# A change to a kernel

A Trainium2 kernel in Tile for eight cores. Each change is traced through the code before it is run; then its result is given, and at the end why.

## The inputs

From the reference program:

~~~python
kernel_name = 'mk_conv_preact_d4_conv_nchw8_2fc29a'
~~~

The reference program's inputs, by name, type and shape, before any split over the cores:

~~~text
x: bfloat16 [8192, 8, 16, 16]
L0_conv_core0: bfloat16 [1, 8, 8, 8]
L0_conv_core1: bfloat16 [8, 16, 16, 8]
L0_conv_core2: bfloat16 [8, 16, 16, 1]
L0_conv_bias: bfloat16 [8, 16, 16]
L1_conv_lin_w: bfloat16 [8, 8, 9]
L1_conv_lin_b: bfloat16 [8, 8]
L1_conv_gamma: bfloat16 [8]
L1_conv_beta: bfloat16 [8]
L2_conv_weight: bfloat16 [8, 8, 3, 3]
L2_conv_bias: bfloat16 [8]
L3_conv_weight: bfloat16 [8, 8, 3, 3]
L3_conv_bias: bfloat16 [8]
~~~

## The kernel

This version passes the check below.

~~~python
import numpy as np
import concourse.bass as bass
from concourse import mybir
from concourse.libnrt import get_dma_mask_from_physical, logical_to_physical_core_id, PhysicalAddress
BF = mybir.dt.bfloat16
F16 = mybir.dt.float16
F32 = mybir.dt.float32
ALU = mybir.AluOpType
AF = mybir.ActivationFunctionType
AX = mybir.AxisListType
ET = mybir.EngineType
PSUM = bass.MemoryType.PSUM
MAGIC = 12582912.0
SHIFT = 1536.0
EPS = 1e-5
GROUPS = [list(range(8))]
NB = 1024
CHUNKS = [(0, 128), (128, 128), (256, 256), (512, 256), (768, 128), (896, 128)]
TILES3 = [(128 * i, 128) for i in range(8)]
SPLIT3 = [4, 2, 2, 2, 2, 2, 2, 2]
SLOTS = 3
CHUNKS2 = [(0, 128), (128, 256), (384, 256), (640, 256), (896, 128)]
CB = 256
def input_shard_spec():
    return {"x": (("core_a", "core_b", "hbm"), None, None, None)}
def _consts():
    p = np.arange(128)
    ident = np.eye(128, dtype=np.float32)
    h = p % 16
    ho = np.arange(16)
    m = np.zeros((128, 3, 16), np.float32)
    m3 = np.zeros((128, 3, 16), np.float32)
    for dy in range(3):
        m[:, dy, :] = (h[:, None] == ho[None, :] + dy - 1)
        src = np.clip(ho + dy - 1, 0, 15)
        m3[:, dy, :] = (h[:, None] == src[None, :])
    oneh = (p[:, None] // 16 == np.arange(8)[None, :]).astype(np.float32)
    m1 = (p[:, None] % 16 == np.arange(16)[None, :]).astype(np.float32)
    gind = (p[:, None] // 32 == np.arange(4)[None, :]).astype(np.float32) / 512.0
    q1 = (p[:, None] // 8 % 4 == np.arange(4)[None, :]).astype(np.float32)
    chind = oneh / 128.0
    exp = np.zeros((128, 128), np.float32)
    exp[:8, :] = oneh.T
    r2e = np.zeros((128, 128), np.float32)
    r2e[:8, :] = (p[None, :] % 8 == np.arange(8)[:, None])
    def pack(cols):
        off, o = [], 0
        for c in cols:
            off.append((o, o + c.shape[1]))
            o += c.shape[1]
        return np.ascontiguousarray(np.concatenate(cols, axis=1).astype(np.float32)), off
    return pack([ident, gind, exp, r2e, m1, q1]), pack([ident, m.reshape(128, 48), m3.reshape(128, 48), chind, exp])
def kernel(tc, ins, outs):
    nc = tc.nc
    ins = {k: t[tuple(slice(None) for _ in t.shape)] for k, t in ins.items()}
    out = outs[0].rearrange("b c h w -> b (c h w)")
    x = ins["x"].rearrange("b c h w -> b (c h w)")
    v, s, pe, g, sp = nc.vector, nc.scalar, nc.tensor, nc.gpsimd, nc.sync
    (cbd, boff), (cfd, off) = _consts()
    cbdram = nc.inline_tensor(cbd.astype(mybir.dt.np(BF)), name="constb")
    cdram = nc.inline_tensor(cfd, name="consts")
    from contextlib import ExitStack
    with ExitStack() as es:
        cst = es.enter_context(tc.tile_pool(name="cst", bufs=1))
        keep = es.enter_context(tc.tile_pool(name="keep", bufs=1))
        small = es.enter_context(tc.tile_pool(name="small", bufs=3))
        psM = es.enter_context(tc.tile_pool(name="psM", bufs=8, space=PSUM))
        def bank(dt=F32):
            return psM.tile([128, 512 if dt == F32 else 1024], dt, name="psm")
        sbank = bank
        xt = keep.tile([128, 16, NB], BF, name="xt")
        mrs = keep.tile([128, 2, NB], BF, name="mrs")
        bnst = keep.tile([128, 32, 6], F32, name="bnst")
        epsc = keep.tile([128, 1], F32, name="epsc")
        v.memset(epsc[:], EPS)
        onesr = keep.tile([1, 128], F32, name="onesr")
        v.memset(onesr[:], 1.0)
        c1536 = keep.tile([128, 1], F16, name="c1536")
        v.memset(c1536[:], SHIFT)
        cmax = keep.tile([128, len(CHUNKS2)], F32, name="cmax")
        ph1 = ExitStack()
        wp = ph1.enter_context(tc.tile_pool(name="wp", bufs=1))
        xp = ph1.enter_context(tc.tile_pool(name="xp", bufs=3))
        ck = ph1.enter_context(tc.tile_pool(name="ck", bufs=2))
        sqp = ph1.enter_context(tc.tile_pool(name="sqp", bufs=2))
        W = wp.tile([128, 16, 16, 128], BF, name="W")
        su = ExitStack()
        p0 = su.enter_context(tc.tile_pool(name="p0", bufs=1))
        xbs = {}
        def load_x(t):
            xb = xp.tile([128, 2048], BF, name="xb")
            sp.dma_start(out=xb[:], in_=x[128 * t:128 * t + 128, :])
            xbs[t] = xb
        c0 = p0.tile([64, 8], BF, name="c0")
        s.dma_start(out=c0[:], in_=ins["L0_conv_core0"].rearrange("a n m r -> (a n m) r"))
        load_x(0)
        cb = cst.tile([128, cbd.shape[1]], BF, name="cb")
        s.dma_start(out=cb[:], in_=cbdram[:, :])
        G1r = p0.tile([128, 16, 8], BF, name="G1r")
        for r1 in range(8):
            (s, sp, g)[r1 % 3].dma_start(out=G1r[16 * r1:16 * r1 + 16],
                                         in_=ins["L0_conv_core1"][r1].rearrange("n m r -> m n r"))
        c2 = p0.tile([8, 256], BF, name="c2")
        s.dma_start(out=c2[:], in_=ins["L0_conv_core2"].rearrange("r n m a -> r (n m a)"))
        warm = small.tile([128, 1], F32, name="warm")
        s.activation(warm[:], epsc[:], AF.Abs_reciprocal_sqrt)
        load_x(1)
        b0b = p0.tile([128, 16], BF, name="b0b")
        s.dma_start(out=b0b[:], in_=ins["L0_conv_bias"].rearrange("a b c -> (a b) c"))
        load_x(2)
        cf = cst.tile([128, cfd.shape[1]], F32, name="cf")
        sp.dma_start(out=cf[:], in_=cdram[:, :])
        wsm = cst.tile([8, 3, 72], BF, name="wsm")
        sp.dma_start(out=wsm[:, 0, :], in_=ins["L1_conv_lin_w"].rearrange("i o k -> i (o k)"))
        for j, nm in ((1, "L2_conv_weight"), (2, "L3_conv_weight")):
            sp.dma_start(out=wsm[:, j, :].rearrange("i (o k) -> i o k", o=8),
                         in_=ins[nm].rearrange("o i a b -> i o (a b)"))
        wfull = p0.tile([128, 2, 576], BF, name="wfull")
        for j, nm in ((0, "L2_conv_weight"), (1, "L3_conv_weight")):
            sp.dma_start(out=wfull[:, j, :],
                         in_=ins[nm].rearrange("o i a b -> (o i a b)").unsqueeze(0).to_broadcast([128, 576]))
        lb = p0.tile([8, 8], BF, name="lb")
        sp.dma_start(out=lb[:], in_=ins["L1_conv_lin_b"].rearrange("i o -> o i"))
        smc = p0.tile([8, 4], BF, name="smc")
        for j, nm in enumerate(("L1_conv_gamma", "L1_conv_beta", "L2_conv_bias")):
            sp.dma_start(out=smc[:, j:j + 1], in_=ins[nm].unsqueeze(1))
        b3s = p0.tile([1, 8], BF, name="b3s")
        sp.dma_start(out=b3s[:], in_=ins["L3_conv_bias"].unsqueeze(0))
        def cv(i):
            return cf[:, off[i][0]:off[i][1]]
        def cbv(i, n=128):
            return cb[0:n, boff[i][0]:boff[i][1]]
        ident, gind, expb, exr, m1m, q1m = cbv(0), cbv(1), cbv(2, 8), cbv(3, 8), cbv(4), cbv(5)
        identf, M1v, M3v, chind = cv(0), cv(1), cv(2), cv(3)
        expf = cf[0:8, off[4][0]:off[4][1]]
        b0 = cst.tile([128, 16], F32, name="b0")
        b3row = cst.tile([1, 512], BF, name="b3row")
        onesb = cst.tile([1, 128], BF, name="onesb")
        v.memset(onesb[:], 1.0)
        def spread(ms, j, src, rs, nt, m=128):
            d = ms[0:m, 0:nt, j, :].rearrange("p t (g k) -> p t g k", g=4)
            src = src.unsqueeze(3).to_broadcast([m, nt, 4, 32])
            if rs:
                s.activation(d, src, AF.Abs_reciprocal_sqrt)
            else:
                v.tensor_copy(d, src)
        def bcast_stats(ms, dst, nt, m=128):
            ps = sbank()
            psv = ps[:, 0:2 * m * nt].rearrange("p (a b) -> p a b", a=2)
            for t in range(nt):
                for j in range(2):
                    pe.matmul(psv[:, j, m * t:m * t + m], lhsT=ms[0:m, t, j, :],
                              rhs=ident[0:m, 0:m], start=True, stop=True)
            s.copy(dst, psv)
        def stats(xch, sqch, ms, nt, m=128):
            ps_ = sbank()
            ps = ps_[0:m, 0:nt * 8].rearrange("p (t j k) -> p t j k", t=nt, j=2)
            for t in range(nt):
                for j, src in enumerate((xch, sqch)):
                    for w in range(16):
                        pe.matmul(ps[:, t, j, :], lhsT=src[:, w, m * t:m * t + m], rhs=gind,
                                  start=(w == 0), stop=(w == 15))
            m2 = small.tile([128, 2, 4], F32, name="m2")[0:m, 0:nt]
            s.activation(m2, ps[:, :, 0, :], AF.Square)
            vv = small.tile([128, 2, 4], F32, name="vv")[0:m, 0:nt]
            v.scalar_tensor_tensor(vv, ps[:, :, 1, :], EPS, m2, ALU.add, ALU.subtract)
            v.tensor_scalar(vv, vv, EPS, None, ALU.max)
            spread(ms, 1, vv, True, nt, m)
            spread(ms, 0, ps[:, :, 0, :], False, nt, m)
        def norm_half(dst, src, mean, rstd, k, parts=2, e=v):
            wl = 16 // parts
            w = slice(wl * k, wl * k + wl)
            n = src.shape[2]
            e.tensor_tensor(dst[:, w], src[:, w], mean.unsqueeze(1).to_broadcast([128, wl, n]), ALU.subtract)
            v.tensor_tensor(dst[:, w], dst[:, w], rstd.unsqueeze(1).to_broadcast([128, wl, n]), ALU.mult)
        def conv_group(L, src, n, j, evict):
            wn = 512 // n
            ps = bank()
            psv = ps[:].rearrange("p (a b) -> p a b", a=wn)
            w0, w1 = wn * j, wn * j + wn
            pe.matmul(psv, lhsT=L[:, 1, :], rhs=src[:, w0:w1, :], start=True, stop=False)
            a = max(w0, 1)
            pe.matmul(psv[:, a - w0:, :], lhsT=L[:, 0, :], rhs=src[:, a - 1:w1 - 1, :], start=False, stop=False)
            b = min(w1, 15)
            pe.matmul(psv[:, 0:b - w0, :], lhsT=L[:, 2, :], rhs=src[:, w0 + 1:b + 1, :], start=False, stop=True)
            evict(w0, wn, psv, ps)
        c0x = p0.tile([64, 8, 16], BF, name="c0x")
        Am = p0.tile([128, 64, 16], BF, name="Am")
        G01 = p0.tile([128, 8, 128], BF, name="G01")
        G2r = p0.tile([128, 256], BF, name="G2r")
        Bq = p0.tile([128, 256, 4], BF, name="Bq")
        def tt_setup():
            v.tensor_copy(c0x[:], c0[:].unsqueeze(2).to_broadcast([64, 8, 16]))
            psg = bank()
            pe.matmul(psg[:, 0:64], lhsT=c0x[:].rearrange("p a b -> p (a b)"), rhs=ident[0:64, 0:64], start=True, stop=True)
            for half in range(2):
                hs_ = slice(32 * half, 32 * half + 32)
                v.tensor_tensor(Am[:, hs_, :], psg[:, hs_].unsqueeze(2).to_broadcast([128, 32, 16]),
                                m1m.unsqueeze(1).to_broadcast([128, 32, 16]), ALU.mult)
            ps2 = bank()
            pe.matmul(ps2[:, 0:256], lhsT=exr, rhs=c2[:], start=True, stop=True)
            s.copy(G2r[:], ps2[:, 0:256])
            for half in range(2):
                ps = bank()
                pe.matmul(ps[:], lhsT=G1r[:].rearrange("p a b -> p (a b)"),
                          rhs=Am[:, 32 * half:32 * half + 32, :].rearrange("p a b -> p (a b)"), start=True, stop=True)
                s.copy(G01[:, 4 * half:4 * half + 4, :].rearrange("p a b -> p (a b)"), ps[:])
            for a, b in ((0, 64), (64, 256)):
                g.tensor_tensor(Bq[:, a:b], G2r[:, a:b].unsqueeze(2).to_broadcast([128, b - a, 4]),
                                q1m.unsqueeze(1).to_broadcast([128, b - a, 4]), ALU.mult)
        def build_w(n2p, nh):
            pss = [bank() for _ in range(4)]
            for k in range(4):
                for qd in range(4):
                    r = slice(32 * qd, 32 * qd + 32)
                    pe.matmul(pss[qd][:, 128 * k:128 * k + 128], lhsT=G01[r, 4 * nh + k, :],
                              rhs=Bq[r, 32 * n2p:32 * n2p + 32, :].rearrange("p a b -> p (a b)"), start=True, stop=True)
            for qd in range(4):
                dst = W[:, 2 * n2p:2 * n2p + 2, :, 64 * nh:64 * nh + 64].rearrange(
                    "p a m (k q n) -> p k (a m) q n", k=4, q=4)[:, :, :, qd, :]
                src = pss[qd][:].rearrange("p (k m n) -> p k m n", k=4, m=32)
                (s.copy, v.tensor_copy, s.copy, s.copy, s.copy, v.tensor_copy, s.copy, s.copy)[
                    4 * nh + qd](dst, src)
        xns, st_, hs, sqs = {}, {}, {}, {}
        def chunk_tile(d, pool, c, nm):
            b, n = CHUNKS[c]
            if n == 128 and b % 256 == 128:
                d[c] = (d[c - 1][0], 128)
            else:
                d[c] = (pool.tile([128, 16, CB], BF, name=nm), 0)
        def part(d, c):
            t, o = d[c]
            return t[:, :, o:o + CHUNKS[c][1]]
        def prep_load(c):
            b, n = CHUNKS[c]
            for t in range(n // 128):
                if b // 128 + t not in xbs:
                    load_x(b // 128 + t)
        def prep_stats(c, t):
            b, n = CHUNKS[c]
            if t == 0:
                st_[c] = (small.tile([128, 2, 4, 2], F32, name="mv"), small.tile([128, 2, 2, 128], BF, name="ms0"))
            mv, ms0 = st_[c]
            xb = xbs[b // 128 + t]
            st6 = small.tile([128, 4, 6], F32, name="st6")
            for gi in range(4):
                v.bn_stats(st6[:, gi, :], xb[:, 512 * gi:512 * gi + 512])
            for gi in range(4):
                v.bn_aggr(mv[:, t, gi, :], st6[:, gi, :])
            if t == n // 128 - 1:
                nt = n // 128
                v.tensor_scalar(mv[:, 0:nt, :, 1], mv[:, 0:nt, :, 1], EPS, None, ALU.add)
                spread(ms0[:], 1, mv[:, 0:nt, :, 1], True, nt)
                spread(ms0[:], 0, mv[:, 0:nt, :, 0], False, nt)
        def prep_tr(c, t, wq):
            b, n = CHUNKS[c]
            xb = xbs[b // 128 + t]
            xbv = xb[:].rearrange("p (k w) -> p w k", w=16)
            pt = bank(BF)
            for k in range(8):
                pe.transpose(pt[:, 128 * k:128 * k + 128], xbv[:, 8 * wq + k, :], ident)
            s.copy(xt[:, 8 * wq:8 * wq + 8, b + 128 * t:b + 128 * t + 128], pt[:].rearrange("p (a b) -> p a b", a=8))
        def prep_bc(c):
            n = CHUNKS[c][1]
            bst = small.tile([128, 2, CB], BF, name="bst")
            bcast_stats(st_[c][1][:], bst[:, :, 0:n], n // 128)
            st_[c] = bst
            chunk_tile(xns, ck, c, "xn")
        def prep_norm(c, k, parts=4):
            b, n = CHUNKS[c]
            bst = st_[c]
            norm_half(part(xns, c), xt[:, :, b:b + n], bst[:, 0, 0:n], bst[:, 1, 0:n], k, parts,
                      g if c == 2 else v)
        def l0(c, n2):
            b, n = CHUNKS[c]
            cs = slice(b, b + n)
            if n2 == 0:
                chunk_tile(sqs, sqp, c, "sq")
            xn, sq = part(xns, c), part(sqs, c)
            ps = bank()
            for m2 in range(16):
                pe.matmul(ps[:, 0:n], lhsT=W[:, n2, m2, :], rhs=xn[:, m2, :], start=(m2 == 0), stop=(m2 == 15))
            v.scalar_tensor_tensor(xt[:, n2, cs], ps[:, 0:n], b0[:, n2:n2 + 1], xt[:, n2, cs], ALU.add, ALU.add)
            s.activation(sq[:, n2, :], xt[:, n2, cs], AF.Square)
        def post_stats(c):
            b, n = CHUNKS[c]
            ms = small.tile([128, 2, 2, 128], BF, name="ms")
            stats(xt[:, :, b:b + n], part(sqs, c), ms[:], n // 128)
            hs[c] = ms
        def post_bc(c):
            b, n = CHUNKS[c]
            bst = small.tile([128, 2, CB], BF, name="bst")
            bcast_stats(hs[c][:], bst[:, :, 0:n], n // 128)
            hs[c] = bst
        def post_norm(c, k, parts=4):
            b, n = CHUNKS[c]
            bst = hs[c]
            norm_half(part(sqs, c), xt[:, :, b:b + n], bst[:, 0, 0:n], bst[:, 1, 0:n], k, parts)
        bnc = [0]
        def post_conv(c, j):
            b, n = CHUNKS[c]
            def ev1(w0, wn, psv, ps):
                v.bn_stats(bnst[:, bnc[0], :], ps[:])
                bnc[0] += 1
                s.activation(y1[:, w0:w0 + wn, b:b + n], psv, AF.Identity, bias=colb[:, 0:1])
            conv_group(L1, part(sqs, c), n, j, ev1)
        L1 = cst.tile([128, 3, 128], BF, name="L1")
        L2 = cst.tile([128, 3, 128], F16, name="L2")
        L3 = cst.tile([128, 3, 128], BF, name="L3")
        colb = cst.tile([128, 2], F32, name="colb")
        gb = cst.tile([8, 2], F32, name="gb")
        swt = cst.tile([128, 2], F32, name="swt")
        ssum = cst.tile([128, 3], F32, name="ssum")
        def conv_weights():
            v.tensor_copy(gb[:], smc[:, 0:2])
            v.tensor_copy(b3row[:].rearrange("p (w o h) -> p w o h", w=4, o=8),
                          b3s[:].unsqueeze(1).unsqueeze(3).to_broadcast([1, 4, 8, 16]))
            smf = small.tile([8, 2], F32, name="smf")
            v.tensor_reduce(smf[:, 0:1], lb[:], AX.X, ALU.add)
            v.tensor_copy(smf[:, 1:2], smc[:, 2:3])
            ps = sbank()
            pe.matmul(ps[:, 0:216], lhsT=expb, rhs=wsm[:].rearrange("p a b -> p (a b)"), start=True, stop=True)
            wrep = p0.tile([128, 3, 72], F32, name="wrep")
            v.tensor_copy(wrep[:].rearrange("p a b -> p (a b)"), ps[:, 0:216])
            ps = sbank()
            pe.matmul(ps[:, 0:2], lhsT=expf, rhs=smf[:], start=True, stop=True)
            v.tensor_copy(colb[:], ps[:, 0:2])
            v.tensor_reduce(swt[:, 1:2], wfull[:, 0, :], AX.X, ALU.max, apply_absolute_value=True)
            v.reciprocal(swt[:, 0:1], swt[:, 1:2])
            v.tensor_scalar(swt[:, 0:1], swt[:, 0:1], 127.0, None, ALU.mult)
            v.tensor_scalar(wrep[:, 1, :], wrep[:, 1, :], swt[:, 0:1], None, ALU.mult)
            v.tensor_scalar(wrep[:, 1, :], wrep[:, 1, :], MAGIC, MAGIC, ALU.add, ALU.subtract)
            v.tensor_scalar(wrep[:, 1, :], wrep[:, 1, :], 127.0, -127.0, ALU.min, ALU.max)
            mw = small.tile([128, 8], F32, name="mw")
            v.tensor_reduce(mw[:], wfull[:, 1, :].rearrange("p (o k) -> p o k", o=8), AX.X, ALU.add, apply_absolute_value=True)
            v.tensor_scalar(mw[:], mw[:], 1.0 / 72.0, None, ALU.mult)
            s.activation(wrep[:, 2, :], wrep[:, 2, :], AF.Sign)
            v.tensor_tensor(wrep[:, 2, :].rearrange("p (o k) -> p o k", o=8),
                            wrep[:, 2, :].rearrange("p (o k) -> p o k", o=8),
                            mw[:].unsqueeze(2).to_broadcast([128, 8, 9]), ALU.mult)
            for j, (L, M) in enumerate(((L1, M1v), (L2, M1v), (L3, M3v))):
                wr = wrep[:, j, :].rearrange("p (o y x) -> p y x o", o=8, y=3, x=3)
                tm = []
                for dy in range(3):
                    t = p0.tile([128, 3, 8, 16], F32, name="tm%d" % dy)
                    g.tensor_tensor(t[:], wr[:, dy].unsqueeze(3).to_broadcast([128, 3, 8, 16]),
                                    M[:, dy * 16:(dy + 1) * 16].unsqueeze(1).unsqueeze(1).to_broadcast([128, 3, 8, 16]),
                                    ALU.mult)
                    tm.append(t)
                g.tensor_tensor(tm[0][:], tm[0][:], tm[1][:], ALU.add)
                g.tensor_tensor(L[:].rearrange("p x (o h) -> p x o h", o=8), tm[0][:], tm[2][:], ALU.add)
        def col_sums():
            ps = sbank()
            for j, dxs in enumerate(((0, 1, 2), (1, 2), (0, 1))):
                for k, dx in enumerate(dxs):
                    pe.matmul(ps[:, j:j + 1], lhsT=L2[:, dx, :], rhs=c1536[:], start=(k == 0), stop=(k == len(dxs) - 1))
            v.tensor_copy(ssum[:], ps[:, 0:3])
        def run(plan, k):
            for f, *a in plan.get(k, ()):
                f(*a)
        def add(plan, k, *fa):
            plan.setdefault(k, []).append(fa)
        def prep_plan(plan, c):
            nt = CHUNKS[c][1] // 128
            add(plan, 0, prep_load, c)
            for t in range(nt):
                add(plan, 1 + t, prep_stats, c, t)
                for wq in range(2):
                    add(plan, 4 + 2 * t + wq, prep_tr, c, t, wq)
            add(plan, 9, prep_bc, c)
            for k in range(4):
                add(plan, 11 + k, prep_norm, c, k)
        def post_plan(plan, c, late=False):
            add(plan, 0, post_stats, c)
            add(plan, 3, post_bc, c)
            for k in range(4):
                add(plan, 3 + k, post_norm, c, k)
            ng = 16 * CHUNKS[c][1] // 512
            for j in range(ng):
                add(plan, 16 if late else 7 + j * 4 // ng, post_conv, c, j)
        tt_setup()
        prep_stats(0, 0)
        prep_tr(0, 0, 0)
        prep_tr(0, 0, 1)
        prep_bc(0)
        for nh in range(2):
            build_w(0, nh)
        v.tensor_copy(b0[:], b0b[:])
        for k in range(4):
            prep_norm(0, k)
        for nh in range(2):
            build_w(1, nh)
        pa, pb = {}, {}
        add(pa, 0, prep_stats, 1, 0)
        add(pa, 1, prep_tr, 1, 0, 0)
        add(pa, 2, prep_tr, 1, 0, 1)
        add(pa, 3, prep_bc, 1)
        for k in range(4):
            add(pa, 4 + k // 2, prep_norm, 1, k)
        prep_plan(pb, 2)
        add(pb, 3, conv_weights)
        order = [(0, k) for k in range(6)]
        na, nb = 6, 0
        while nb < 16:
            k = min(4 if nb < 8 else 3, na - nb)
            order += [(1, nb + j) for j in range(k)]
            nb += k
            k = min(2, 16 - na)
            order += [(0, na + j) for j in range(k)]
            na += k
        built = 2
        for c, n2 in order:
            l0(c, n2)
            run(pa if c == 0 else pb, n2)
            if c == 0 and n2 % 2 == 1 and built < 8:
                build_w(built, 0)
                build_w(built, 1)
                built += 1
        su.close()
        yp = ph1.enter_context(tc.tile_pool(name="yp", bufs=1))
        y1 = yp.tile([128, 16, NB], BF, name="y1")
        last = len(CHUNKS) - 1
        for c in range(2, last + 1):
            plan = {}
            if c == 2:
                post_plan(plan, 0)
            post_plan(plan, c - 1, c == last)
            if c < last:
                prep_plan(plan, c + 1)
            for n2 in range(16):
                l0(c, n2)
                run(plan, n2)
        end = {}
        post_plan(end, last)
        run(end, 0)
        run(plan, 16)
        for k in range(1, 16):
            run(end, k)
        col_sums()
        bmv = small.tile([128, 2], F32, name="bmv")
        v.bn_aggr(bmv[:], bnst[:].rearrange("p a b -> p (a b)"))
        b2 = small.tile([128, 2], F32, name="b2")
        v.tensor_scalar(b2[:, 0:1], bmv[:, 0:1], colb[:, 0:1], -1.0, ALU.add, ALU.mult)
        v.scalar_tensor_tensor(b2[:, 1:2], b2[:, 0:1], b2[:, 0:1], bmv[:, 1:2], ALU.mult, ALU.add)
        ps = sbank()
        pe.matmul(ps[0:8, 0:2], lhsT=chind, rhs=b2[:], start=True, stop=True)
        bnl = keep.tile([8, 2], F32, name="bnl")
        bng = keep.tile([8, 8, 2], F32, name="bng")
        v.tensor_copy(bnl[:], ps[0:8, 0:2])
        with tc.collective(replica_groups=GROUPS, shared_outs=[bng[:]], sems=1) as cc:
            (rs,) = cc.sems
            inc = cc.remote_dma_broadcast_einops(bng[:], bnl[:], remote_sem=rs, repeat="R p f -> S p R f")
            cc.wait_inc(rs, inc, acquire=[bng[:]])
        bnm = small.tile([8, 2], F32, name="bnm")
        v.tensor_reduce(bnm[:], bng[:].rearrange("p r f -> p f r"), AX.X, ALU.add)
        bv = small.tile([8, 2], F32, name="bv")
        v.scalar_tensor_tensor(bv[:, 0:1], bnm[:, 0:1], bnm[:, 0:1], bnm[:, 1:2], ALU.mult, ALU.subtract)
        v.tensor_scalar(bv[:, 0:1], bv[:, 0:1], -1.0, 0.0, ALU.mult, ALU.max)
        s.activation(bv[:, 1:2], bv[:, 0:1], AF.Abs_reciprocal_sqrt, bias=epsc[0:8, :])
        sst = small.tile([8, 2], F32, name="sst")
        v.tensor_tensor(sst[:, 0:1], bv[:, 1:2], gb[:, 0:1], ALU.mult)
        v.scalar_tensor_tensor(sst[:, 1:2], bnm[:, 0:1], sst[:, 0:1], gb[:, 1:2], ALU.mult, ALU.add)
        ps = sbank()
        pe.matmul(ps[:, 0:2], lhsT=expf, rhs=sst[:], start=True, stop=True)
        bns = keep.tile([128, 2], F32, name="bns")
        v.tensor_copy(bns[:], ps[:, 0:2])
        ms2s = {}
        def p2_relu(c):
            b, n = CHUNKS2[c]
            cs = slice(b, b + n)
            for w in (slice(0, 8), slice(8, 16)):
                s.activation(y1[:, w, cs], y1[:, w, cs], AF.Relu, bias=bns[:, 1:2], scale=bns[:, 0:1])
            for e, w in ((g if 0 < c < len(CHUNKS2) - 1 else v, slice(0, 8)), (v, slice(8, 16))):
                e.tensor_tensor(xt[:, w, cs], xt[:, w, cs], y1[:, w, cs], ALU.add)
        def p2_sq(c):
            b, n = CHUNKS2[c]
            sqs[c] = sqp.tile([128, 16, CB], BF, name="sq")
            a = 16
            if 0 < c < len(CHUNKS2) - 1:
                a = 12
                g.tensor_tensor(sqs[c][:, a:16, 0:n], xt[:, a:16, b:b + n], xt[:, a:16, b:b + n], ALU.mult)
            s.activation(sqs[c][:, 0:a, 0:n], xt[:, 0:a, b:b + n], AF.Square)
        def p2_stats(c):
            b, n = CHUNKS2[c]
            ms2s[c] = small.tile([128, 2, 2, 128], BF, name="ms")
            stats(xt[:, :, b:b + n], sqs[c][:, :, 0:n], ms2s[c][:], n // 128)
        def p2_bc(c):
            b, n = CHUNKS2[c]
            bcast_stats(ms2s[c][:], mrs[:, :, b:b + n], n // 128)
        def p2_tree(c):
            b, n = CHUNKS2[c]
            cs = slice(b, b + n)
            ext = keep.tile([128, 2, CB], BF, name="ext", bufs=4)
            both = ck.tile([128, 16, CB], BF, name="xn")
            for op in (ALU.min, ALU.max):
                t = both[:, 0:8] if op == ALU.min else both[:, 8:16]
                v.tensor_tensor(t[:, 0:8, 0:n], xt[:, 0:8, cs], xt[:, 8:16, cs], op)
                for k in (4, 2):
                    v.tensor_tensor(t[:, 0:k, 0:n], t[:, 0:k, 0:n], t[:, k:2 * k, 0:n], op)
                v.tensor_tensor(ext[:, int(op == ALU.max), 0:n], t[:, 0, 0:n], t[:, 1, 0:n], op)
            hs[c] = ext
        def p2_fin(c):
            b, n = CHUNKS2[c]
            mn, mx = hs[c][:, 0, 0:n], hs[c][:, 1, 0:n]
            mean, rstd = mrs[:, 0, b:b + n], mrs[:, 1, b:b + n]
            v.tensor_tensor(mx, mx, mean, ALU.subtract)
            v.tensor_tensor(mn, mean, mn, ALU.subtract)
            v.tensor_tensor(mx, mx, mn, ALU.max)
            v.tensor_tensor(mx, mx, rstd, ALU.mult)
            v.tensor_reduce(cmax[:, c:c + 1], mx, AX.X, ALU.max)
        n2c = len(CHUNKS2)
        p2_relu(0)
        for c in range(n2c + 2):
            if c + 1 < n2c:
                p2_relu(c + 1)
            if c < n2c:
                p2_tree(c)
            if 1 <= c <= n2c:
                p2_sq(c - 1)
                p2_stats(c - 1)
            if c >= 2:
                p2_bc(c - 2)
                p2_fin(c - 2)
        ph1.close()
        rp = es.enter_context(tc.tile_pool(name="rp", bufs=1, reuse_waits="tile"))
        wk = es.enter_context(tc.tile_pool(name="wk", bufs=2, reuse_waits="tile"))
        op_ = es.enter_context(tc.tile_pool(name="op", bufs=3, reuse_waits="tile"))
        qs, N3 = {}, len(TILES3)
        def q3(i, e=v):
            b, n = TILES3[i]
            ts = slice(b, b + n)
            q = wk.tile([128, 16, 128], BF, name="q", bufs=3)[:, :, 0:n]
            for k in range(2):
                w = slice(8 * k, 8 * k + 8)
                for j, op in ((0, ALU.subtract), (1, ALU.mult)):
                    e.tensor_tensor(q[:, w], q[:, w] if j else xt[:, w, ts],
                                    mrs[:, j, ts].unsqueeze(1).to_broadcast([128, 8, n]), op)
            return q
        qs[0] = q3(0, g)
        man = ExitStack()
        man.enter_context(tc.manual_schedule(engines={ET.PE, ET.DVE}))
        pm = small.tile([128, 1], F32, name="pm")
        v.tensor_reduce(pm[:], cmax[:], AX.X, ALU.max)
        ps = sbank()
        pe.transpose(ps[0:1, 0:128], pm[:], identf)
        gml = keep.tile([1, 1], F32, name="gml")
        gmg = keep.tile([1, 8], F32, name="gmg")
        v.tensor_reduce(gml[:], ps[0:1, 0:128], AX.X, ALU.max)
        with tc.collective(replica_groups=GROUPS, shared_outs=[gmg[:]], sems=1) as cc:
            (rs,) = cc.sems
            inc = cc.remote_dma_broadcast_einops(gmg[:], gml[:], remote_sem=rs, repeat="R p f -> S p (R f)")
            cc.wait_inc(rs, inc, acquire=[gmg[:]])
        qs[1] = q3(1)
        def keep_warm(k):
            psd = bank()
            for _ in range(k):
                pe.matmul(psd[:, 0:400], lhsT=ident, rhs=cb[:, 0:400], start=True, stop=True)
        keep_warm(10)
        ps = sbank()
        pe.matmul(ps[:, 0:8], lhsT=onesr[:], rhs=gmg[:], start=True, stop=True)
        keep_warm(5)
        gm = small.tile([128, 2], F32, name="gm")
        scl = keep.tile([128, 3], F32, name="scl")
        b2t = keep.tile([128, 3], F32, name="b2t")
        v.tensor_reduce(gm[:, 0:1], ps[:, 0:8], AX.X, ALU.max)
        v.reciprocal(gm[:, 1:2], gm[:, 0:1])
        v.tensor_scalar(scl[:, 0:1], gm[:, 1:2], 127.0, None, ALU.mult)
        outv = out.rearrange("(r b) f -> b r f", r=8)
        qis, t2s, h3 = {}, {}, {}
        def scales():
            v.tensor_scalar(scl[:, 1:2], gm[:, 0:1], swt[:, 1:2], 1.0 / (127.0 * 127.0), ALU.mult, ALU.mult)
            v.tensor_scalar(scl[:, 2:3], scl[:, 1:2], -1.0, None, ALU.mult)
            v.tensor_scalar(b2t[:], ssum[:], scl[:, 2:3], colb[:, 1:2], ALU.mult, ALU.add)
        def s1(i, halves=(0, 1)):
            if 0 in halves:
                q = qs.pop(i) if i in qs else q3(i)
                qis[i] = (wk.tile([128, 16, 128], F16, name="qi", bufs=3), q)
            qi, q = qis[i]
            for k in halves:
                w = slice(8 * k, 8 * k + 8)
                v.tensor_scalar(qi[:, w], q[:, w], scl[:, 0:1], SHIFT, ALU.mult, ALU.add)
                v.tensor_scalar(qi[:, w], qi[:, w], SHIFT + 127.0, SHIFT - 127.0, ALU.min, ALU.max)
        def ev2(i, j, ps, on_act=True):
            t2 = t2s[i]
            for a, b, col in ((0, 1, 1), (1, 15, 0), (15, 16, 2)):
                a, b = max(a, 4 * j), min(b, 4 * j + 4)
                if a >= b:
                    continue
                src = ps[:, 128 * (a - 4 * j):128 * (b - 4 * j)].rearrange("p (a b) -> p a b", a=b - a)
                if on_act:
                    s.activation(t2[:, a:b, :], src, AF.Identity, bias=b2t[:, col:col + 1], scale=scl[:, 1:2])
                else:
                    v.tensor_scalar(t2[:, a:b, :], src, scl[:, 1:2], b2t[:, col:col + 1], ALU.mult, ALU.add)
        def s2(i, groups=(0, 1, 2, 3), ev=True):
            if 0 in groups:
                t2s[i] = wk.tile([128, 16, 128], BF, name="t2", bufs=2)
            got = []
            for j in groups:
                def take(w0, wn, psv, ps, j=j):
                    got.append(ps)
                    if ev:
                        ev2(i, j, ps)
                conv_group(L2, qis[i][0], 128, j, take)
            return got
        def s3(i):
            b, n = TILES3[i]
            ts = slice(b, b + n)
            sq = wk.tile([128, 16, 128], BF, name="sq", bufs=3)[:, :, 0:n]
            for w in (slice(0, 8), slice(8, 16)):
                v.tensor_tensor(xt[:, w, ts], xt[:, w, ts], t2s[i][:, w], ALU.add)
                s.activation(sq[:, w], xt[:, w, ts], AF.Square)
            sqs[i] = sq
        def first_tile():
            sq = sqs[0] = wk.tile([128, 16, 128], BF, name="sq", bufs=3)
            ts = slice(0, 128)
            def add(j):
                w = slice(4 * j, 4 * j + 4)
                v.tensor_tensor(xt[:, w, ts], xt[:, w, ts], t2s[0][:, w], ALU.add)
            def square(j, on_act=True):
                w = slice(4 * j, 4 * j + 4)
                if on_act:
                    s.activation(sq[:, w], xt[:, w, ts], AF.Square)
                else:
                    v.tensor_tensor(sq[:, w], xt[:, w, ts], xt[:, w, ts], ALU.mult)
            ps = s2(0, ev=False)
            ev2(0, 0, ps[0])
            ev2(0, 1, ps[1], False)
            ev2(0, 2, ps[2])
            add(0)
            square(0)
            add(1)
            square(1)
            ev2(0, 3, ps[3], False)
            add(2)
            square(2)
            add(3)
            square(3, False)
            keep_warm(3)
            s1(1, (0,))
            ms = s4a(0)
            s1(1, (1,))
            s4b(0, ms)
            s2(1, (0, 1))
            s5(0, 4)
            s6(0)
            s2(1, (2, 3))
        def s4a(i):
            ms = small.tile([128, 1, 2, 128], BF, name="ms3")
            stats(xt[:, :, 128 * i:128 * i + 128], sqs[i], ms, 1)
            return ms
        def s4b(i, ms):
            bst = h3[i] = small.tile([128, 2, 128], BF, name="bst3")
            bcast_stats(ms, bst, 1)
        def s5(i, parts=2):
            ts = slice(128 * i, 128 * i + 128)
            for k in range(parts):
                norm_half(sqs[i], xt[:, :, ts], h3[i][:, 0, :], h3[i][:, 1, :], k, parts)
        def s6(i):
            b, n = TILES3[i]
            ts = slice(b, b + n)
            h = sqs[i]
            ot = op_.tile([128, 128, 16], BF, name="ot")
            for wq in range(4):
                ps = bank()
                pe.matmul(ps[0:n, :], lhsT=onesb[:, 0:n], rhs=b3row[:], start=True, stop=False)
                for k in range(4):
                    w = 4 * wq + k
                    o_ = ps[0:n, 128 * k:128 * k + 128]
                    pe.matmul(o_, lhsT=h[:, w, :], rhs=L3[:, 1, :], start=False, stop=False)
                    pe.matmul(o_, lhsT=h[:, max(w - 1, 0), :], rhs=L3[:, 0, :], start=False, stop=False)
                    pe.matmul(o_, lhsT=h[:, min(w + 1, 15), :], rhs=L3[:, 2, :], start=False, stop=False)
                    pe.matmul(o_, lhsT=xt[:, w, ts], rhs=ident, start=False, stop=(k == 3))
                (v.tensor_copy if wq % 2 else s.copy)(
                    ot[0:n, :, 4 * wq:4 * wq + 4], ps[0:n, :].rearrange("p (w k) -> p k w", w=4))
            of = ot[0:n].rearrange("p k w -> p (k w)")
            rv = rvs[i % SLOTS]
            np_ = SPLIT3[i]
            rows = [slice(n // np_ * j, n // np_ * (j + 1)) for j in range(np_)]
            half = [slice(0, 64), slice(64, 128)]
            for arm in tc.SwitchCoreId([ET.Pool, ET.SP]):
                rank = arm.logical % 8
                me = int(arm) % 128
                phys = [logical_to_physical_core_id(arm.logical - rank + r, arm.node_id_4) for r in range(8)]
                def ones(a, b):
                    return bin(get_dma_mask_from_physical(a, b)).count("1")
                def to(r):
                    pa = PhysicalAddress.from_phys(phys[r], node_id=arm.node_id_4)
                    return dict(pid=pa.pnc, routing_id=pa.rid, dma_engine_mask=get_dma_mask_from_physical(me, phys[r]))
                if rank == 0:
                    if i == 0:
                        cc.wait_entry_barrier(synchronizes=[])
                    sp.dma_start(out=out[ts, :], in_=of)
                    for rw, rs in zip(rows, data[i]):
                        cc.wait_inc(rs, sum(ones(phys[r], me) for r in range(1, 8)), acquire=[rv[rw]])
                        sp.dma_start(out=outv[b + rw.start:b + rw.stop, 1:8, :], in_=rv[rw])
                    if i + SLOTS < N3:
                        for rw, cr in zip(half, credit[i + SLOTS]):
                            cc.remote_sem_update_broadcast(cr, release=[rv[rw]])
                            cc.wait_inc(cr, 2, block_collective=True)
                else:
                    for j, (rw, rs) in enumerate(zip(rows, data[i])):
                        if i >= SLOTS:
                            cc.wait_inc(credit[i][j], 2, block_collective=True)
                        cc.remote_dma(rv[rw, rank - 1, :], of[rw], remote_sem=rs, **to(0))
        rvs = [rp.tile([128, 7, 2048], BF, name="rv%d" % k) for k in range(SLOTS)]
        nd = sum(SPLIT3)
        nk = 2 * (N3 - SLOTS)
        with tc.collective(replica_groups=GROUPS, shared_outs=[t[:] for t in rvs], sems=nd + nk) as cc:
            data, credit, k = [], {}, 0
            for i in range(N3):
                data.append(cc.sems[k:k + SPLIT3[i]])
                k += SPLIT3[i]
            for i in range(SLOTS, N3):
                credit[i] = cc.sems[k:k + 2]
                k += 2
            s1(0)
            scales()
            first_tile()
            man.close()
            s3(1)
            s1(2)
            s2(2)
            for i in range(1, N3):
                s4b(i, s4a(i))
                if i + 1 < N3:
                    s3(i + 1)
                s5(i)
                if i + 2 < N3:
                    s1(i + 2)
                    s2(i + 2)
                s6(i)
~~~

## The check

Each version is built for the chip and then run in the instruction-level simulator with its race detector on. The run must end, and the outputs must be finite and agree with the reference within bounds. A version can fail by a data race, a semaphore race, a deadlock, NaN or inf, wrong values, a read of memory that it has not written, or a refusal by the build. The simulator fills memory that was never written with NaN and refuses most reads of bytes that still belong to an earlier tile. Tile gives a tile its slot at its first write; tiles of one tag take their slots in the order in which the code first writes them, while other ready work may be reordered; a deadlock over slots is found when the kernel is built.

## Change 1, to the kernel above

~~~diff
--- before.py
+++ after.py
@@ -49,7 +49,11 @@
             off.append((o, o + c.shape[1]))
             o += c.shape[1]
         return np.ascontiguousarray(np.concatenate(cols, axis=1).astype(np.float32)), off
-    return pack([ident, gind, exp, r2e, m1, q1]), pack([ident, m.reshape(128, 48), m3.reshape(128, 48), chind, exp])
+    blk = (p[:, None] // 32 == p[None, :] // 32).astype(np.float32) / 512.0
+    diag = (p[:, None] % 64 == np.arange(64)[None, :]).astype(np.float32) / 512.0
+    ones = np.ones((128, 32), np.float32)
+    return (pack([ident, gind, exp, r2e, m1, q1, blk]),
+            pack([ident, m.reshape(128, 48), m3.reshape(128, 48), chind, exp, diag, ones]))
 def kernel(tc, ins, outs):
     nc = tc.nc
     ins = {k: t[tuple(slice(None) for _ in t.shape)] for k, t in ins.items()}
@@ -133,6 +137,7 @@
         ident, gind, expb, exr, m1m, q1m = cbv(0), cbv(1), cbv(2, 8), cbv(3, 8), cbv(4), cbv(5)
         identf, M1v, M3v, chind = cv(0), cv(1), cv(2), cv(3)
         expf = cf[0:8, off[4][0]:off[4][1]]
+        blk, diag, ones32 = cbv(6), cv(5), cv(6)
         b0 = cst.tile([128, 16], F32, name="b0")
         b3row = cst.tile([1, 512], BF, name="b3row")
         onesb = cst.tile([1, 128], BF, name="onesb")
@@ -464,7 +469,7 @@
         pe.matmul(ps[:, 0:2], lhsT=expf, rhs=sst[:], start=True, stop=True)
         bns = keep.tile([128, 2], F32, name="bns")
         v.tensor_copy(bns[:], ps[:, 0:2])
-        ms2s = {}
+        grams = {}
         def p2_relu(c):
             b, n = CHUNKS2[c]
             cs = slice(b, b + n)
@@ -472,21 +477,43 @@
                 s.activation(y1[:, w, cs], y1[:, w, cs], AF.Relu, bias=bns[:, 1:2], scale=bns[:, 0:1])
             for e, w in ((g if 0 < c < len(CHUNKS2) - 1 else v, slice(0, 8)), (v, slice(8, 16))):
                 e.tensor_tensor(xt[:, w, cs], xt[:, w, cs], y1[:, w, cs], ALU.add)
-        def p2_sq(c):
+        def p2_gram(c):
             b, n = CHUNKS2[c]
-            sqs[c] = sqp.tile([128, 16, CB], BF, name="sq")
-            a = 16
-            if 0 < c < len(CHUNKS2) - 1:
-                a = 12
-                g.tensor_tensor(sqs[c][:, a:16, 0:n], xt[:, a:16, b:b + n], xt[:, a:16, b:b + n], ALU.mult)
-            s.activation(sqs[c][:, 0:a, 0:n], xt[:, 0:a, b:b + n], AF.Square)
-        def p2_stats(c):
+            G = [bank() for _ in range(4)]
+            M = bank()
+            for t in range(n // 128):
+                for w in range(16):
+                    for q in range(4):
+                        for h in range(2):
+                            o = b + 128 * t + 64 * h
+                            xs = xt[32 * q:32 * q + 32, w, o:o + 64]
+                            pe.matmul(G[q][64 * h:64 * h + 64, 64 * t:64 * t + 64], lhsT=xs, rhs=xs,
+                                      start=(w == 0), stop=(w == 15))
+            for w in range(16):
+                pe.matmul(M[:, 0:n], lhsT=blk, rhs=xt[:, w, b:b + n], start=(w == 0), stop=(w == 15))
+            grams[c] = (G, M)
+        def p2_var(c):
             b, n = CHUNKS2[c]
-            ms2s[c] = small.tile([128, 2, 2, 128], BF, name="ms")
-            stats(xt[:, :, b:b + n], sqs[c][:, :, 0:n], ms2s[c][:], n // 128)
-        def p2_bc(c):
-            b, n = CHUNKS2[c]
-            bcast_stats(ms2s[c][:], mrs[:, :, b:b + n], n // 128)
+            nt = n // 128
+            G, M = grams[c]
+            scr = xp.tile([128, 1024], F32, name="xb")
+            mk = scr[:, 0:512].rearrange("p (q t k) -> p q t k", q=4, t=2)
+            for q in range(4):
+                v.tensor_tensor(mk[:, q, 0:nt], G[q][:, 0:64 * nt].rearrange("p (t k) -> p t k", t=nt),
+                                diag.unsqueeze(1).to_broadcast([128, nt, 64]), ALU.mult)
+            for t in range(nt):
+                for h in range(2):
+                    for q in range(4):
+                        r = slice(64 * h, 64 * h + 64)
+                        o = 256 + 128 * t + 64 * h
+                        pe.matmul(M[32 * q:32 * q + 32, o:o + 64], lhsT=ones32[r], rhs=mk[r, q, t],
+                                  start=True, stop=True)
+            msq = scr[:, 512:768]
+            s.activation(msq[:, 0:n], M[:, 0:n], AF.Square)
+            s.copy(mrs[:, 0, b:b + n], M[:, 0:n])
+            v.scalar_tensor_tensor(msq[:, 0:n], M[:, 256:256 + n], EPS, msq[:, 0:n], ALU.add, ALU.subtract)
+            v.tensor_scalar(msq[:, 0:n], msq[:, 0:n], EPS, None, ALU.max)
+            s.activation(mrs[:, 1, b:b + n], msq[:, 0:n], AF.Abs_reciprocal_sqrt)
         def p2_tree(c):
             b, n = CHUNKS2[c]
             cs = slice(b, b + n)
@@ -510,17 +537,15 @@
             v.tensor_reduce(cmax[:, c:c + 1], mx, AX.X, ALU.max)
         n2c = len(CHUNKS2)
         p2_relu(0)
-        for c in range(n2c + 2):
+        for c in range(n2c + 1):
             if c + 1 < n2c:
                 p2_relu(c + 1)
             if c < n2c:
+                p2_gram(c)
                 p2_tree(c)
-            if 1 <= c <= n2c:
-                p2_sq(c - 1)
-                p2_stats(c - 1)
-            if c >= 2:
-                p2_bc(c - 2)
-                p2_fin(c - 2)
+                p2_var(c)
+            if c >= 1:
+                p2_fin(c - 1)
         ph1.close()
         rp = es.enter_context(tc.tile_pool(name="rp", bufs=1, reuse_waits="tile"))
         wk = es.enter_context(tc.tile_pool(name="wk", bufs=2, reuse_waits="tile"))
~~~

### Trace

1. Hunks in order.
 - `_consts`: bf16 pack gains `blk` (128 columns); fp32 pack gains `diag` (64) and `ones` (32).
 - Names: `blk, diag, ones32 = cbv(6), cv(5), cv(6)`.
 - `grams` replaces `ms2s`.
 - `p2_sq`, `p2_stats` and `p2_bc` go. `p2_gram` takes five "psm" banks per chunk (`G[0..3]`, `M`). `p2_var` takes one "xb" slot of `xp`, writes more of `M`, then `mrs`.
 - The driver loop shrinks to n2c + 1 = 6 trips.

2. Constants. The bf16 pack order is ident, gind, exp, r2e, m1, q1, blk, so index 6 is `blk`. The fp32 order is ident, m, m3, chind, exp, diag, ones, so 5 and 6 are right. Growth per partition is 128·2 = 256 bytes plus 96·4 = 384 bytes, 640 in all; the large phase-one tiles (W 65536, xt 32768, y1 32768, ck 16384, sqp 16384, xp 12288, mrs 4096) total 180224, and constants, stats and `ext` bring it to roughly 207000 against about 212800. The growth is small.

3. Is the mathematics of the Gram path right? For q, h, t the product `lhsT=xs, rhs=xs` yields G[q][64h+i, 64t+j] = sum over 32 partitions and 16 w of x_i·x_j. `diag` keeps j == p % 64, scaled by 1/512, and 32·16 = 512. The ones matmul sums the 64 partitions of half h, leaving the diagonal at column 256+128t+64h+j, replicated to 32 partitions of quadrant q. `M[:, 256:256+n]` is therefore E[x²] per token and per partition group, in the layout the old broadcast gave. `blk` gives the mean likewise. The variance adds and clamps EPS as `stats` did. Values agree.

4. PSUM accumulation in `p2_gram`. Order is t, w, q, h. For t=0, w=0 the start matmul of (q=0,h=0) clears bank G[0], quadrants 0 and 1; (q=0,h=1) clears quadrants 2 and 3. They do not overlap. At t=1, w=0 the start clears the bits but not the data of the finished t=0 columns. The Trainium skill's page on PSUM states that only bits are cleared, so columns 0–63 survive.

5. Row tiles in `p2_gram`. Operands at partitions 32q give row tile q, and each q writes its own tile `G[q]`. The two halves h are column tiles, in different quadrants of one bank. No bank is shared by two row tiles here; `build_w` keeps the same separation with `pss[qd]`.

6. Slots. Each chunk needs five of eight banks. Trip c writes G and M in `p2_gram(c)`; the next chunk's first three fit, and the others follow the release by `p2_var(c)`, which precedes them in code. No wait points backwards. For "xb", [128,1024] fp32 is 4096 bytes, equal to 2048 bf16, with three slots; the old loads were all read in `prep_tr`.

7. Operands of `p2_var`. The mask product has one PSUM input (G) and one SBUF input (`diag`). The later `scalar_tensor_tensor` reads M from PSUM and msq from SBUF. `mk` occupies 4·2·64 = 512 fp32, `msq` 512 to 768; nothing overlaps. With nt=1 only t=0 is written and read. Legal and initialised.

8. Row tiles in `p2_var`. The lines are `pe.matmul(M[32 * q:32 * q + 32, o:o + 64], lhsT=ones32[r], rhs=mk[r, q, t], start=True, stop=True)` with r = 64h to 64h+64. Contraction is 64 partitions starting at 0 or 64, so h selects the row tile, (0) or (64), while q selects the column tile. Do both row tiles write one bank? Chunk 0, t=0: h=0 writes M quadrants 0,1,2,3 at columns 256–319; then h=1 writes M quadrants 0,1,2,3 at columns 320–383. `M` is a single 2 KiB bank, so both row tiles target the same bank and, for equal q, the same quadrant.

9. Does something order them? Both are TensorE instructions. All four `mk[:, q]` products are written before either half, and no other engine touches M between h=0 and h=1, so no semaphore wait stands between. Only queue order remains. The tensor-engine page of the Trainium skill says matmuls on different row groups run concurrently, starting a few ns apart, and the PSUM page says different row tiles may not access one bank at the same time: two writes from different row tiles of one tiling mode into one bank and quadrant raise a collision, at four or more fp32 columns. Here each writes 64 columns.

10. Does separation by the q loop close it? Between (h=0,q=0) and (h=1,q=0) stand three matmuls on other column tiles, which themselves may overlap. And (h=0,q=3) is directly followed by (h=1,q=0), another row tile of the same bank. In-order completion does not make the accesses disjoint in time. Chunk 1 (nt=2) repeats the switch h=0, 1, 0, 1. Disjoint columns do not help, since the rule is per bank. The start flag of h=1 also clears bits of h=0's quadrant, though those groups are already closed, so values alone would survive.

11. Remaining places. ScalarE and VectorE reads of M follow the PE writes through bank-level dependencies. `mrs` is written before `p2_fin(c-1)` in the next trip, and the last trip c=5 runs only `p2_fin(4)`. `sqs` is refilled in phase three by `first_tile` and `s3` before use. These hold.

12. Weighing: values, space, slots and initialisation all close. What stays open is the pair of unordered writes by row tiles 0 and 64 into bank M in `p2_var`, met in the first chunk. The forecast is a PSUM bank conflict; residual doubt is whether the detector treats these matmuls as overlapping.

Verdict before the run: it fails with a data race (chance of passing: 20 in 100).

### Result

The version failed with a data race.

~~~text
concourse.bass_interp.WorkerRaceCondition: Worker process crashed during simulation: 1 (exit code 1), 2 (exit code 1), 3 (exit code 1), 4 (exit code 1), 5 (exit code 1), 6 (exit code 1), 7 (exit code 1), 8 (exit code 1)
Worker 1 raised bass_rust.PsumBankConflict: PSUM bank conflict (core 0): PE WRITE(psm_3462) and the earlier PE WRITE(psm_3462) both use PSUM bank 6, partitions 0-31, and nothing orders them: the earlier instruction is PE instruction #4924 and engine PE is only synchronized with PE instructions through #4891. PSUM collision: two Tensor Engine matmuls from different row tiles (stationary operands at SBUF partitions 0 and 64, tiling mode 64x32) write the same PSUM bank quadrant (partitions 0-31 and 0-31) without ordering. The PE array runs different row tiles of one tiling mode concurrently; on t [cut]
Prior Instruction I-3622 :  PE Matmult wait:S[DVE_88]>=375 out=[dt.float32@psm_3462_set+256:[[512, 32], [1, 64]]] in=[dt.float32@xb_3617_set:[[1024, 64], [1, 64]], dt.float32@cf_157_set+424:[[456, 64], [1, 32]]] start_tensor_calc=True stop_tensor_calc=True tile_size=(64, 32) tile_position=(0, 0)  layer=timed_kernel
Current Instruction I-3626 :  PE Matmult out=[dt.float32@psm_3462_set+320:[[512, 32], [1, 64]]] in=[dt.float32@xb_3617_set+65536:[[1024, 64], [1, 64]], dt.float32@cf_157_set+29608:[[456, 64], [1, 32]]] start_tensor_calc=True stop_tensor_calc=True tile_size=(64, 32) tile_position=(64, 0)  layer=timed_kernel
Prior Instruction Traceback:
File "kernel.py", line 546, in kernel
p2_var(c)
File "kernel.py", line 509, in p2_var
pe.matmul(M[32 * q:32 * q + 32, o:o + 64], lhsT=ones32[r], rhs=mk[r, q, t],
~~~

## Trying a fix

Steps 8 to 10 found this: I-3622 (q=0, h=0, psm_3462+256) and I-3626 (q=0, h=1, psm_3462+320) are row tiles 0 and 64 of `M`, both on partitions 0-31. Each `h` needs its own bank; `p2_gram` already separates its row tiles.

~~~diff
--- before.py
+++ after.py
@@ -499,4 +499,5 @@
             scr = xp.tile([128, 1024], F32, name="xb")
             mk = scr[:, 0:512].rearrange("p (q t k) -> p q t k", q=4, t=2)
+            V = [bank() for _ in range(2)]
             for q in range(4):
                 v.tensor_tensor(mk[:, q, 0:nt], G[q][:, 0:64 * nt].rearrange("p (t k) -> p t k", t=nt),
@@ -506,11 +507,13 @@
                     for q in range(4):
                         r = slice(64 * h, 64 * h + 64)
-                        o = 256 + 128 * t + 64 * h
-                        pe.matmul(M[32 * q:32 * q + 32, o:o + 64], lhsT=ones32[r], rhs=mk[r, q, t],
+                        pe.matmul(V[h][32 * q:32 * q + 32, 64 * t:64 * t + 64], lhsT=ones32[r], rhs=mk[r, q, t],
                                   start=True, stop=True)
             msq = scr[:, 512:768]
             s.activation(msq[:, 0:n], M[:, 0:n], AF.Square)
             s.copy(mrs[:, 0, b:b + n], M[:, 0:n])
-            v.scalar_tensor_tensor(msq[:, 0:n], M[:, 256:256 + n], EPS, msq[:, 0:n], ALU.add, ALU.subtract)
+            msv = msq[:, 0:n].rearrange("p (t h k) -> p t h k", t=nt, h=2)
+            for h in range(2):
+                v.scalar_tensor_tensor(msv[:, :, h, :], V[h][:, 0:64 * nt].rearrange("p (t k) -> p t k", t=nt),
+                                       EPS, msv[:, :, h, :], ALU.add, ALU.subtract)
             v.tensor_scalar(msq[:, 0:n], msq[:, 0:n], EPS, None, ALU.max)
             s.activation(mrs[:, 1, b:b + n], msq[:, 0:n], AF.Abs_reciprocal_sqrt)
~~~

Each row tile of the ones products now writes its own live tile, so no bank meets both. A chunk takes seven of eight banks, and all seven are released by code before the next chunk's later banks are needed, so no slot wait points backwards. The strided view of `msq` restores token order 128t+64h+k. The remaining risk is a later fault in the Gram path, such as accuracy, that the abort hid. Chance of passing: 86 in 100.

The patched version passed the check.

The run passed, so the reported pair is gone and no fault in the Gram path or in accuracy showed; the patched version was not run on a chip. The patch cures the fault: `V[0]` and `V[1]` are live together, so they hold different banks. It gives up two more banks a chunk: seven of eight instead of five, leaving one free for the next chunk's `G` tiles. The mathematics of the change stays.

## Why change 1 failed

The deciding rule is in both the message and the Trainium skill's PSUM page: different row tiles must not write one bank quadrant at once, and disjoint columns do not help. Before the change, `p2_stats` and `p2_bc` contracted over all 128 partitions, so one row tile wrote. On trn2 such overlapping writes were measured to raise error 1004 at four or more fp32 columns. This kernel was not run on a chip.

The trace in hindsight. The forecast before the first run was right, and the message settles step 12's doubt about whether the detector treats the matmuls as overlapping. Step 10's count of three matmuls between equal q is right. Its "the rule is per bank" follows the vendor's wording on the PSUM page; the message and the measurement there name a bank quadrant. Its pair (h=0,q=3) and (h=1,q=0) lies in different quadrants and is not the pair reported.

Step 9 goes too far with "no semaphore wait stands between". The four products come before both halves only in code order, and the matmuls of q = 1 to 3 each read their own product, so they may wait for VectorE. Such a wait does not wait for the earlier TensorE write, so its conclusion that only queue order remains is right.

In step 2 the listed tiles total 180224 bytes and the growth is 640. The remainder is not itemised, but the patched version built, so the space suffices.

Step 5 holds: in `p2_gram` each q has its own `G[q]`, and those lines are unchanged in the patched version. Step 6 counts five banks a chunk, with three of the next chunk's fitting beside them. That was right for the failing version; in the patched one the counts are seven and one.

To carry over. When matmuls contract over different slices of the partitions, work out the row tile and tiling mode of each and check that no two different row tiles of one tiling mode write the same PSUM bank quadrant without a wait for the earlier write or an explicit drain between them, even at disjoint columns.
